# Two layers: selective scan and linear mixing, each with top-2 expert MLPs

A Trainium2 kernel in raw Bass, and a series of changes to it. Each change is traced through the code, then its result is given.

One Python plan, built by `make_plan`, lists work items in order, and every engine walks the same plan, acting on the kinds it handles. In each of 128 scan steps Pool forms `dBx`, ACT writes the decay to `pA`, DVE scans into one of two `h` slots, PE transposes that slot into the two halves of `pH`, and DVE sums them; `mix_out` closes each chunk of 16 steps. Expert jobs run beside this on two lanes as `tile`, `up`, `gate` and `flip` items, where PE multiplies into `pG`, `pU` or `p1`, ACT applies `Tanh`, and DVE forms the gated product `hj`. Most other matmuls and transposes share the bank `pM`, whose uses are numbered in `use`: PE raises `bank_full` for a use, and `bank_read` is raised, in most branches by ACT, once it has been read out. Counted semaphores are the only order between engines.

## The inputs

The reference program's inputs, by name, type and shape:

~~~text
L0_attn_x: float32 [4, 1024, 128]
L0_attn_W_in: float32 [128, 512]
L0_attn_conv_w: float32 [256, 4]
L0_attn_conv_b: float32 [256]
L0_attn_W_x: float32 [256, 96]
L0_attn_W_dt: float32 [64, 256]
L0_attn_b_dt: float32 [256]
L0_attn_A_log: float32 [256, 16]
L0_attn_D_param: float32 [256]
L0_attn_W_out: float32 [256, 128]
L0_ffn_gate_w: float32 [8, 128]
L0_ffn_w1: float32 [8, 128, 352]
L0_ffn_w2: float32 [8, 352, 128]
L0_ffn_w3: float32 [8, 128, 352]
L0_ffn_sw1: float32 [128, 192]
L0_ffn_sw2: float32 [192, 128]
L0_ffn_sw3: float32 [128, 192]
L1_attn_queries: float32 [4, 32, 128]
L1_attn_combiners: float32 [4, 128, 32]
L1_ffn_gate_w: float32 [8, 128]
L1_ffn_w_gate: float32 [8, 128, 176]
L1_ffn_w_up: float32 [8, 128, 176]
L1_ffn_w_down: float32 [8, 176, 128]
L1_ffn_sw_gate: float32 [128, 176]
L1_ffn_sw_up: float32 [128, 176]
L1_ffn_sw_down: float32 [176, 128]
L1_ffn_shared_gate_w: float32 [1, 128]
~~~

## The kernel

This version passes the check below. Parts that the changes do not touch are left out, as marked.

~~~python
from contextlib import ExitStack
import concourse.bass as bass
from concourse import mybir
F32 = mybir.dt.float32
U32 = mybir.dt.uint32
ALU = mybir.AluOpType
ACT = mybir.ActivationFunctionType
AX = mybir.AxisListType.X
P = 128
NB, L = 4, 1024
CT = L // P
HALF = 512
CH = NB * L // HALF
HT = HALF // P
NS = 16
DI = 256
DK = DI // P
R = 64
NE = 8
TOPK = 2
H0, S0, H1 = 352, 192, 176
HID = {(0, "routed"): H0, (0, "shared"): S0, (1, "routed"): H1, (1, "shared"): H1}
TILES = (TOPK * L + NE * (P - 1)) // P
YROWS = (TILES + CT) * P
GB = 2
NG = NS // GB
EPS = 1e-5
STEPS = CH * NS
def chunks(width):
    return [min(P, width - a) for a in range(0, width, P)]
def make_plan():
    extras = {}
    def at(step, *stage):
        extras.setdefault(step, []).append(stage)
    avail = {}
    def front(l, b, s, per_step):
        at(s, "norm", l, b)
        at(s + 1, "xT", l, b, 0)
# ... lines 39 to 52 left out
        avail[l, b, "routed"] = s + 5 + TOPK * CT // per_step
    def mixer_front(q, s):
        for k in range(DK):
            at(s, "xs", q, k)
        at(s + 1, "conv", q, 0)
        at(s + 2, "conv", q, 1)
        at(s + 3, "xc", q)
        at(s + 4, "dbl", q)
        at(s + 5, "ct", q)
        at(s + 6, "dtr", q)
        at(s + 7, "soft", q)
        at(s + 8, "dt", q)
# ... lines 65 to 121 left out
    fetched, tiled = [0, 0], [0, 0]
    def slot(lane, new, step):
        cur, out = running[lane], waiting[lane]
        if new is None and cur is None and out is None:
            return
        if cur is not None:
            plan.append(("gate", lane, cur))
        if new is not None:
            while fetched[lane] < min(new + 5, len(lanes[lane])) and avail[lanes[lane][fetched[lane]][:3]] <= step:
                plan.append(("tile", lane, fetched[lane]))
                fetched[lane] += 1
            first = None
            if tiled[lane] <= new:
                tiled[lane] = new + 1
                first = new
            ahead = None
            if fetched[lane] > new + 1:
                tiled[lane] = new + 2
                ahead = new + 1
            plan.append(("up", lane, new, first, ahead))
        if cur is not None or out is not None:
            plan.append(("flip", lane, cur, out))
        running[lane], waiting[lane] = new, cur
    for step in range(max(end + 3, max(extras) + 1)):
        q, n = divmod(step, NS)
        new = starts.get((step, 0), {})
        if step < STEPS:
            plan.append(("scan", step))
        slot(0, new.get(0), step)
        slot(1, new.get(1), step)
        if 0 < step <= STEPS:
            plan.append(("sum", step - 1))
            if n == 0:
                plan.append(("mix_out", q - 1))
        if step < STEPS:
            plan.append(("hflip", step))
        if (step, 1) in starts:
            slot(0, starts[step, 1][0], step)
        plan += extras.get(step, [])
    return plan, lanes
def program(nc, T, out):
    plan, lanes = make_plan()
    use, flip_use = {}, {}
    def takes(*key):
        use[key] = len(use) + 1
    fronts, combos = [], []
    for it in plan:
        if it[0] in ("xT", "logits", "rank", "xs", "dbl", "ct", "z", "mix_out", "gram", "attn"):
            takes(*it)
        elif it[0] == "mixmat":
            takes("pm", it[1])
            takes("wm", it[1])
# ... lines 174 to 176 left out
        elif it[0] == "flip":
            takes(*it)
            if it[2] is not None:
                flip_use[it[1], it[2]] = len(use)
        if it[0] == "norm":
            fronts.append(it[1:])
        if it[0] == "combine":
            combos.append(it[1:])
    front_no = {f: n + 1 for n, f in enumerate(fronts)}
    combo_no = {f: n for n, f in enumerate(combos)}
    gram_no = {f[1]: n + 1 for n, f in enumerate(f for f in fronts if f[0] == 1)}
    routed_before = {i: [sum(j[2] == "routed" for j in lanes[i][:k]) for k in range(len(lanes[i]) + 1)] for i in lanes}
    ends = {(i, j[:2]): k + 1 for i in lanes for k, j in enumerate(lanes[i])}
    mix_stores = [it for it in plan if it[0] in ("mix_out", "attn")]
    mix_no = {it: n for n, it in enumerate(mix_stores)}
    tile_ahead = {it[2]: routed_before[0][it[4]] + 1 for it in plan
                  if it[0] == "up" and it[1] == 0 and it[4] is not None and lanes[0][it[4]][2] == "routed"}
    wide_before = [sum(2 * HID[j[0], j[2]] > 512 for j in lanes[0][:k]) for k in range(len(lanes[0]) + 1)]
    carries = [sum((m // NS) % 2 == 0 for m in range(N + 1)) for N in range(STEPS)]
    with ExitStack() as ctx:
        def sb(name, shape, dt=F32):
            return ctx.enter_context(nc.sbuf_tensor(name, shape, dt))
        def ps(name, shape):
            return ctx.enter_context(nc.psum_tensor(name, shape, F32))
        def sem(name):
            return ctx.enter_context(nc.semaphore(name))
        w13a = sb("w13a", [P, NE, 2 * H0])
        w2a = sb("w2a", [P, NE, 3, P])
        w13s = sb("w13s", [P, 2 * S0])
        w2s = sb("w2s", [P, 2, P])
# ... lines 207 to 220 left out
        NCONST = 3 * P + NE + NE * CT + TILES + NE
# ... lines 222 to 280 left out
        LW, YR = [H0, H1], 4
# ... lines 282 to 287 left out
        def dram(name, shape):
            return nc.dram_tensor(name, shape, F32, kind="Internal").ap()
# ... lines 290 to 293 left out
        mid = [dram(f"mid{b}", (L, P)) for b in range(NB)]
        pA = ps("pA", [P, DK, HALF])
        pH = ps("pH", [P, 2, 512])
        pG = ps("pG", [P, 512])
        pU = ps("pU", [P, 512])
        p1 = ps("p1", [P, 512])
        pM = ps("pM", [P, 512])
        bank, tile_bank = [pG, p1], [pU, p1]
        TA = 2 * H1
        YA = 3 * P
        mix_loaded, exp_loaded, zeroed, zero_tile = sem("mix_loaded"), sem("exp_loaded"), sem("zeroed"), sem("zero_tile")
        psum_cleared, scaled, decay_exp, prepared = sem("psum_cleared"), sem("scaled"), sem("decay_exp"), sem("prepared")
        bank_full, bank_read = sem("bank_full"), sem("bank_read")
        gate_full = sem("gate_full")
        x_in, stats_ready, ve_ready, rstd_ready, xn_ready = (
            sem("x_in"), sem("stats_ready"), sem("ve_ready"), sem("rstd_ready"), sem("xn_ready"))
        zl_ready, el_ready, picked_ready, slots_ready, sg_ready = (
            sem("zl_ready"), sem("el_ready"), sem("picked_ready"), sem("slots_ready"), sem("sg_ready"))
        scattered = [[sem(f"scattered{l}{i}") for i in range(2)] for l in range(2)]
        halo_ready, conv_ready, thc_ready, xc_ready = sem("halo_ready"), sem("conv_ready"), sem("thc_ready"), sem("xc_ready")
        rows_stored, act_chain, ln_ready, dt_ready, dtx_ready = (
            sem("rows_stored"), sem("act_chain"), sem("ln_ready"), sem("dt_ready"), sem("dtx_ready"))
        b_loaded = [sem("b_loaded0"), sem("b_loaded1")]
        tz_ready, y_ready, accT_full = sem("tz_ready"), sem("y_ready"), sem("accT_full")
        decay_ready, dBx_ready, h_ready, hflip_full, sum_done, carried = (
            sem("decay_ready"), sem("dBx_ready"), sem("h_ready"), sem("hflip_full"), sem("sum_done"), sem("carried"))
        mixed_stored, gathered, fetched, combined, mid_stored, out_stored = (
            sem("mixed_stored"), [sem("gathered0"), sem("gathered1")], sem("fetched"), sem("combined"), sem("mid_stored"),
            sem("out_stored"))
        sum_ready, tg_ready = sem("sum_ready"), sem("tg_ready")
# ... lines 324 to 361 left out
        def _(sp):
            def b_group(G):
                q, g = divmod(G, NG)
                if G % NG == 0:
                    sp.wait_ge(rows_stored, 16 * (q + 1))
                if G >= 2:
                    sp.wait_ge(dBx_ready, GB * (G - 1))
                src = b_rows[q][g * GB:(g + 1) * GB, :].rearrange("(o n) t -> o n t", o=1)
                sp.dma_start(bcb[:, G % 2, :, :], src.broadcast_to([P, GB, HALF])).then_inc(b_loaded[G % 2], 16)
            for kind, *a in plan:
                if kind == "xload":
# ... lines 373 to 376 left out
                    if b == 0:
                        for dst, src in mix_loads:
                            sp.dma_start(dst, src).then_inc(mix_loaded, 16)
                        sp.wait_ge(zero_tile, 1)
                        for l in range(2):
# ... lines 382 to 386 left out
                            if l == 0:
                                for dst, src in exp_loads:
                                    sp.dma_start(dst, src).then_inc(exp_loaded, 16)
                elif kind == "dbl":
                    q, = a
                    sp.wait_ge(bank_read, use["dbl", q])
                    sp.dma_start(b_rows[q], dbl[R:R + NS, :]).then_inc(rows_stored, 16)
                    if q == 0:
                        b_group(0)
                elif kind == "scan":
                    N, = a
                    if N % GB == 0 and N // GB + 1 < CH * NG:
                        b_group(N // GB + 1)
                elif kind == "tile":
                    i, k = a
                    l, b, what, t = lanes[i][k]
                    if what == "routed":
                        m = routed_before[i][k]
                        if m >= 4:
                            sp.wait_ge(tile_full[i], m - 3)
                        sp.wait_ge(scattered[l][b % 2], 16 * TOPK * CT * (b // 2 + 1))
                        sp.dma_start(xg[i][:, m % 4, :], rows_in[l][b % 2][t * P:(t + 1) * P, :]).then_inc(tile_in[i][m % 4], 16)
# ... lines 409 to 414 left out
                elif kind in ("mix_out", "attn"):
                    it = (kind, *a)
                    l, b, m = (0, a[0] // 2, a[0] % 2) if kind == "mix_out" else (1, a[0], a[1])
                    sp.wait_ge(bank_read, use[it])
                    sp.dma_start(mixed[l][b][m * HALF:(m + 1) * HALF, :].rearrange(by_tile, p=P), s_st[:]
                                 ).then_inc(mixed_stored, 16)
                elif kind == "fetch":
# ... lines 422 to 436 left out
                    src = T["L0_attn_x"][b] if l == 0 else mid[b]
                    sp.dma_start(xr[:], src.rearrange(by_tile, p=P)).then_inc(fetched, 16)
                    final = mix_no[("mix_out", 2 * b + 1) if l == 0 else ("attn", b, 1)]
                    sp.wait_ge(mixed_stored, 16 * (final + 1))
# ... lines 441 to 450 left out
        def _(pool):
            for kind, *a in plan:
                if kind == "norm":
                    F = front_no[tuple(a)]
                    if F == 1:
                        pool.wait_ge(mix_loaded, 16 * len(mix_loads))
                    pool.wait_ge(stats_ready, F)
                    if F > 1:
# ... lines 459 to 462 left out
                elif kind == "scatter":
                    l, b, i = a
                    c, k = divmod(i, TOPK)
                    if i == 0:
# ... lines 467 to 469 left out
                        else:
                            for lane in range(2):
                                if (lane, (l, b - 2)) in ends:
                                    pool.wait_ge(tile_full[lane], routed_before[lane][ends[lane, (l, b - 2)]])
                    pool.indirect_dma_start(rows_in[l][b % 2], bass.IndirectOffsetOnAxis(ap=slots[l][b][:, c, k:k + 1], axis=0),
                                            xn[:, c, :], None).then_inc(scattered[l][b % 2], 16)
# ... lines 476 to 489 left out
                elif kind == "scan":
                    N, = a
                    q, n = divmod(N, NS)
                    G = N // GB
                    if n == 0:
                        pool.wait_ge(dtx_ready, q + 1)
                    if N % GB == 0:
                        pool.wait_ge(b_loaded[G % 2], 16 * (G // 2 + 1))
                    if N >= 2:
                        pool.wait_ge(h_ready, 2 * (N - 1))
                    row = bcb[:, G % 2, N % GB:N % GB + 1, :].broadcast_to([P, DK, HALF])
                    pool.tensor_tensor(dBx[:, N % 2], dtx[q % 2][:], row, ALU.mult).then_inc(dBx_ready, 1)
        @block.tensor
        def _(pe):
            mm = pe.matmul
            def take(*key):
                if use[key] > 1:
                    pe.wait_ge(bank_read, use[key] - 1)
            expert_reg = [[pe.alloc_register(f"expert{i}{j}") for j in range(4)] for i in range(2)]
            expert_of = [[None] * 4, [None] * 4]
            for kind, *a in plan:
                if kind == "xload" and a[0] == 0:
                    pe.wait_ge(mix_loaded, 16 * len(mix_loads))
                    pe.wait_ge(prepared, 1)
                elif kind == "xT":
# ... lines 515 to 543 left out
                elif kind == "mixmat":
                    take("pm", a[0])
                    mm(pM[:, 0:P], bd[:], combi[:], start=True, stop=True).then_inc(bank_full, 1)
                    take("wm", a[0])
                    mm(pM[:, 0:P], queryT[:], pm[:], start=True, stop=True).then_inc(bank_full, 1)
                elif kind == "attn":
                    b, m = a
# ... lines 551 to 554 left out
                elif kind in ("xs", "z"):
                    q, k = a
                    take(kind, q, k)
                    w = w_in[:, ((kind == "z") * DK + k) * P:((kind == "z") * DK + k + 1) * P]
                    mm(pM[:], w, xnT[0][q // 2 % 2][:, q % 2 * HALF:(q % 2 + 1) * HALF], start=True, stop=True).then_inc(bank_full, 1)
                elif kind == "dbl":
                    q, = a
# ... lines 562 to 566 left out
                elif kind == "ct":
                    q, = a
                    take("ct", q)
                    for c in range(HT):
                        for k in range(DK):
                            last = mm(pM[:, c * NS:(c + 1) * NS], xc[q % 2][:, k, c * P:(c + 1) * P], w_x[:, k, R + NS:],
                                      start=(k == 0), stop=(k == DK - 1))
                    last.then_inc(bank_full, 1)
                elif kind == "dtr":
                    q, = a
                    for k in range(DK):
                        take("dtr", q, k)
                        mm(pM[:], w_dt[:, k * P:(k + 1) * P], dbl[0:R, :], start=True, stop=True).then_inc(bank_full, 1)
                elif kind == "hflip":
                    N, = a
                    q, n = divmod(N, NS)
                    pe.wait_ge(h_ready, 2 * (N + 1))
                    if n == 0 and q:
                        pe.wait_ge(y_ready, q)
                    for half in range(2):
                        if N:
                            pe.wait_ge(sum_done, 2 * (N - 1) + half + 1)
                        for c in range(2):
                            for k in range(DK):
                                t = 2 * half + c
                                last = pe.transpose(pH[:, half, c * DI + k * P:c * DI + (k + 1) * P], h[:, N % 2, k, t * P:(t + 1) * P], ident)
                        last.then_inc(hflip_full, 1)
                elif kind == "mix_out":
                    q, = a
                    pe.wait_ge(sum_done, 2 * NS * (q + 1))
                    for k in range(DK):
                        for c in range(HT):
# ... lines 599 to 607 left out
                elif kind == "up":
# ... lines 609 to 611 left out
                    else:
                        pe.wait_ge(hj_ready[i], k)
                    def transpose_tile(j):
                        l, b, what, t = lanes[i][j]
                        m = routed_before[i][j]
                        pe.wait_ge(tile_in[i][m % 4], 16 * (m // 4 + 1))
                        pe.transpose(tile_bank[i][:, TA:TA + P], xg[i][:, m % 4, :], ident).then_inc(tile_full[i], 1)
                        pe.wait_ge(slots_ready, front_no[l, b])
                        pe.reg_load(expert_reg[i][j % 4], expert[l][b][0:1, t:t + 1])
                        expert_of[i][j % 4] = pe.snap(expert_reg[i][j % 4], min_val=0, max_val=NE - 1)
                    l, b, what, t = lanes[i][k]
                    hid = HID[l, what]
                    if first is not None and what == "routed":
                        transpose_tile(first)
                    if what == "routed":
                        pe.wait_ge(tile_copied[i], routed_before[i][k] + 1)
                        tok = xgT[i][:]
                        e = expert_of[i][k % 4]
                        w = (w13a, w13b)[l][:, bass.ds(e, 1), :].rearrange("p o h -> p (o h)")
                    else:
                        tok = xnT[l][b % 2][:, t * P:(t + 1) * P]
                        w = w13s[:] if l == 0 else w13b[:, NE, :]
                    if 2 * hid > 512:
                        mm(pG[:, 0:hid], tok, w[:, 0:hid], start=True, stop=True).then_inc(gate_full, 1)
                        mm(pU[:, 0:hid], tok, w[:, hid:2 * hid], start=True, stop=True).then_inc(gu_full[i], 1)
                    else:
                        mm(bank[i][:, 0:2 * hid], tok, w, start=True, stop=True).then_inc(gu_full[i], 1)
                    if ahead is not None and lanes[i][ahead][2] == "routed":
                        transpose_tile(ahead)
                elif kind == "flip":
                    i, k, before_k = a
                    if k is not None:
                        pe.wait_ge(hj_ready[i], k + 1)
                    take(*("flip", *a))
                    if k is not None:
                        for m, w in enumerate(chunks(HID[lanes[i][k][0], lanes[i][k][2]])):
                            last = pe.transpose(pM[0:w, m * P:(m + 1) * P], hj[i][:, k % 2, m * P:m * P + w], ident)
                    if before_k is not None:
                        l, b, what, t = lanes[i][before_k]
                        ks = chunks(HID[l, what])
# ... lines 652 to 656 left out
                        for m, wd in enumerate(ks):
                            last = mm(pM[:, YA:YA + P], hT[i][0:wd, m * P:(m + 1) * P], w[0:wd, m, :],
                                      start=(m == 0), stop=(m == len(ks) - 1))
                    last.then_inc(bank_full, 1)
        @block.scalar
        def _(act):
            A = act.activation
            def decay(N):
                q, n = divmod(N, NS)
                if n == 0:
                    act.wait_ge(dt_ready, q + 1)
                for k in range(DK):
                    if N:
                        act.wait_ge(h_ready, 2 * (N - 1) + k + 1)
                    A(pA[:, k, :], dt[q % 2][:, k, :], ACT.Exp, scale=am[:, k, n:n + 1]).then_inc(decay_ready, 1)
            for kind, *a in plan:
                if kind == "xload" and a[0] == 0:
                    act.wait_ge(mix_loaded, 16 * len(mix_loads))
                    A(am[:], am[:], ACT.Exp).then_inc(decay_exp, 1)
                    act.wait_ge(prepared, 1)
                elif kind == "xT":
                    l, b, m = a
                    act.wait_ge(bank_full, use["xT", l, b, m])
                    A(xnT[l][b % 2][:, m * 512:(m + 1) * 512], pM[:], ACT.Copy).then_inc(bank_read, 1)
                elif kind == "logits":
                    l, b = a
                    act.wait_ge(bank_full, use["logits", l, b])
                    if front_no[l, b] > 1:
                        act.wait_ge(zl_ready, front_no[l, b] - 1)
                    A(lg[:, :, 0:NE + l], pM[:, 0:16 * CT].rearrange("p (c e) -> p c e", e=16)[:, :, 0:NE + l], ACT.Copy
                      ).then_inc(bank_read, 1)
                elif kind == "rank":
                    l, b = a
                    act.wait_ge(bank_full, use["rank", l, b])
                    A(rk[:].rearrange("p c e -> p (c e)"), pM[:, 0:(CT + 1) * NE], ACT.Copy).then_inc(bank_read, 1)
                elif kind == "gram":
                    b, = a
                    act.wait_ge(bank_full, use["gram", b])
                    for c in range(4):
                        r = slice(32 * c, 32 * c + 32)
                        last = A(bd[r, r], pM[r, r], ACT.Copy)
                    last.then_inc(bank_read, 1)
                elif kind == "top":
                    l, b = a
                    F = front_no[l, b]
                    act.wait_ge(zl_ready, F)
                    A(el[:], zl[:], ACT.Exp).then_inc(el_ready, 1)
                    if l == 1:
                        A(sg[:, b, :], lg[:, :, NE], ACT.Tanh, scale=0.5).then_inc(sg_ready, 1)
                elif kind == "mixmat":
                    b, = a
                    act.wait_ge(bank_full, use["pm", b])
                    A(pm[:], pM[:, 0:P], ACT.Copy).then_inc(bank_read, 1)
                    act.wait_ge(bank_full, use["wm", b])
                    for c in range(4):
                        r = slice(32 * c, 32 * c + 32)
                        last = A(bdw[r, r], pM[r, r], ACT.Copy)
                    last.then_inc(bank_read, 1)
                elif kind in ("attn", "mix_out"):
                    it = (kind, *a)
                    act.wait_ge(bank_full, use[it])
                    if mix_no[it]:
                        act.wait_ge(mixed_stored, 16 * mix_no[it])
                    A(s_st[:].rearrange("p c d -> p (c d)"), pM[:], ACT.Copy).then_inc(bank_read, 1)
                elif kind == "xs":
                    q, k = a
                    act.wait_ge(halo_ready, q + 1)
                    act.wait_ge(bank_full, use["xs", q, k])
                    A(xs[:, k, 3:3 + HALF], pM[:], ACT.Copy).then_inc(bank_read, 1)
                elif kind == "xc":
                    q, = a
                    act.wait_ge(conv_ready, 2 * (q + 1))
                    if q:
                        act.wait_ge(dt_ready, q)
                    A(v[:], ca[:], ACT.Tanh).then_inc(thc_ready, 1)
                elif kind == "dbl":
                    q, = a
                    act.wait_ge(bank_full, use["dbl", q])
                    if q:
                        act.wait_ge(rows_stored, 16 * q)
                    A(dbl[:], pM[0:R + NS, :], ACT.Copy).then_inc(bank_read, 1)
                elif kind == "ct":
                    q, = a
                    act.wait_ge(bank_full, use["ct", q])
                    A(ct[:, q % 2, :, :].rearrange("p c n -> p (c n)"), pM[:, 0:HT * NS], ACT.Copy).then_inc(bank_read, 1)
                elif kind == "dtr":
                    q, = a
# ... lines 744 to 755 left out
                elif kind == "z":
                    q, k = a
                    act.wait_ge(bank_full, use["z", q, k])
                    if q:
                        act.wait_ge(y_ready, q)
                    A(zs[:, k, :], pM[:], ACT.Tanh, scale=0.5).then_inc(tz_ready, 1)
                elif kind == "decay":
                    act.wait_ge(prepared, 2)
                    decay(0)
                elif kind == "scan":
                    N, = a
                    q, n = divmod(N, NS)
                    if N + 1 < STEPS:
                        decay(N + 1)
                    if q % 2 == 0:
                        act.wait_ge(h_ready, 2 * N + 2)
                        A(carry[:, :, n], h[:, N % 2, :, HALF - 1], ACT.Copy).then_inc(carried, 1)
                elif kind == "up":
                    i, k, first, ahead = a
                    l, b, what, t = lanes[i][k]
                    hid = HID[l, what]
                    def copy_tile(j):
                        act.wait_ge(tile_full[i], routed_before[i][j] + 1)
                        A(xgT[i][:], tile_bank[i][:, TA:TA + P], ACT.Copy).then_inc(tile_copied[i], 1)
                    if first is not None and what == "routed":
                        copy_tile(first)
                    if 2 * hid > 512:
                        act.wait_ge(gate_full, wide_before[k] + 1)
                        A(tj[i][:, 0:hid], bank[i][:, 0:hid], ACT.Tanh).then_inc(tanh_ready[i], 1)
                    act.wait_ge(gu_full[i], k + 1)
                    if ahead is not None and lanes[i][ahead][2] == "routed":
                        copy_tile(ahead)
                    if 2 * hid <= 512:
                        A(tj[i][:, 0:hid], bank[i][:, 0:hid], ACT.Tanh).then_inc(tanh_ready[i], 1)
                elif kind == "flip":
                    i, k, before_k = a
                    act.wait_ge(bank_full, use[("flip", *a)])
                    if before_k is not None:
                        if before_k >= YR:
                            act.wait_ge(out_rows[i][before_k % YR], 16 * (before_k // YR))
                        last = A(yj[i][:, before_k % YR, :], pM[:, YA:YA + P], ACT.Copy)
                    if k is not None:
                        w = P * len(chunks(HID[lanes[i][k][0], lanes[i][k][2]]))
                        last = A(hT[i][:, 0:w], pM[:, 0:w], ACT.Copy)
                    last.then_inc(bank_read, 1)
                elif kind == "combine":
                    l, b = a
                    n = combo_no[l, b]
                    act.wait_ge(sum_ready, n + 1)
                    A(gy[:, 1], gy[:, 0], ACT.Tanh, scale=0.5).then_inc(tg_ready, 1)
        @block.vector
        def _(dve):
            cnt = [0]
            def link(ins):
                cnt[0] += 1
                ins.then_inc(dve_chain, 1)
                dve.wait_ge(dve_chain, cnt[0])
            def per_token(ap, n):
                return ap.rearrange("p (c o) -> p c o", o=1).broadcast_to([P, CT, n])
            dve.memset(gy[:, 0], 0.0).then_inc(zero_tile, 1)
# ... lines 816 to 819 left out
            dve.memset(bdw[:], 0.0).then_inc(prepared, 1)
            dve.wait_ge(mix_loaded, 16 * len(mix_loads))
            dve.tensor_scalar(cw[:], cw[:], 0.5, None, ALU.mult)
            dve.tensor_scalar(cb[:], cb[:], 0.5, None, ALU.mult)
# ... lines 824 to 826 left out
            for kind, *a in plan:
                if kind == "norm":
                    l, b = a
                    F = front_no[l, b]
# ... lines 831 to 851 left out
                elif kind == "route":
                    l, b = a
                    F = front_no[l, b]
# ... lines 855 to 897 left out
                elif kind == "xs":
                    q, k = a
                    if k == 0:
                        if q % 2 == 0:
                            dve.memset(xs[:, :, 0:3], 0.0).then_inc(halo_ready, 1)
                        else:
                            dve.tensor_copy(xs[:, :, 0:3], xs[:, :, HALF:HALF + 3]).then_inc(halo_ready, 1)
                elif kind == "conv":
                    q, k = a
# ... lines 907 to 938 left out
                elif kind == "scan":
                    N, = a
                    q, n = divmod(N, NS)
                    dve.wait_ge(dBx_ready, N + 1)
                    if N >= 2:
                        dve.wait_ge(hflip_full, 2 * (N - 1))
                        dve.wait_ge(carried, carries[N - 2])
                    if q % 2:
                        dve.wait_ge(carried, q // 2 * NS + n + 1)
                    for k in range(DK):
                        dve.wait_ge(decay_ready, 2 * N + k + 1)
                        dve.tensor_tensor_scan(h[:, N % 2, k, :], pA[:, k, :], dBx[:, N % 2, k, :],
                                               carry[:, k, n:n + 1] if q % 2 else 0.0, ALU.mult, ALU.add).then_inc(h_ready, 1)
                elif kind == "sum":
                    N, = a
# ... lines 954 to 981 left out
                elif kind == "tile":
                    if a[0] == 0 and a[1] == 0:
                        dve.wait_ge(exp_loaded, 16 * len(exp_loads))
                        dve.tensor_scalar(w13a[:, :, 0:H0], w13a[:, :, 0:H0], 0.5, None, ALU.mult)
                        dve.tensor_scalar(w13s[:, 0:S0], w13s[:, 0:S0], 0.5, None, ALU.mult)
                        dve.tensor_scalar(w13b[:, :, 0:H1], w13b[:, :, 0:H1], 0.5, None, ALU.mult).then_inc(scaled, 1)
                elif kind == "gate":
                    i, k = a
                    l, b, what, t = lanes[i][k]
                    hid = HID[l, what]
                    up = pU[:, 0:hid] if 2 * hid > 512 else bank[i][:, hid:2 * hid]
                    dve.wait_ge(tanh_ready[i], k + 1)
                    if k >= 2:
                        dve.wait_ge(bank_full, flip_use[i, k - 2])
                    dve.scalar_tensor_tensor(out=hj[i][:, k % 2, 0:hid], in0=tj[i][:, 0:hid], scalar=1.0, in1=bank[i][:, 0:hid],
                                             op0=ALU.add, op1=ALU.mult).then_inc(a_ready[i], 1)
                    dve.wait_ge(a_ready[i], k + 1)
                    if 2 * hid > 512:
                        dve.wait_ge(gu_full[i], k + 1)
                        if k in tile_ahead:
                            dve.wait_ge(tile_copied[i], tile_ahead[k])
                    dve.tensor_tensor(hj[i][:, k % 2, 0:hid], hj[i][:, k % 2, 0:hid], up, ALU.mult).then_inc(hj_ready[i], 1)
                elif kind == "combine":
                    l, b = a
                    n = combo_no[l, b]
                    dve.wait_ge(gathered[n % 2], 16 * TOPK * CT * (n // 2 + 1))
                    dve.wait_ge(fetched, 48 * (n + 1))
                    for k in range(TOPK):
                        last = dve.tensor_tensor(gy[:, k], gy[:, k], wts[l][b][:, :, k:k + 1].broadcast_to([P, CT, P]), ALU.mult)
                    link(last)
                    if l == 1:
                        link(dve.tensor_tensor(so[:], so[:], per_token(sg[:, b, :], P), ALU.mult))
                    link(dve.tensor_tensor(gy[:, 0], gy[:, 0], gy[:, 1], ALU.add))
# ... lines 1015 to 1020 left out
def kernel(**inputs):
    import numpy as np
    import concourse.bacc as bacc
    from concourse.bass_utils import run_bass_kernel_spmd
    def half(a):
        return np.ascontiguousarray(np.asarray(a).reshape(DK, P).T)
    nc = bacc.Bacc("TRN2", target_bir_lowering=False, num_devices=1)
# ... lines 1028 to 1038 left out
    arrays["const"] = np.ascontiguousarray(np.concatenate([
        np.eye(P), np.triu(np.ones((P, P)), 1), np.ones((P, P)), row * np.arange(NE), row * np.tile(P * np.arange(CT), NE),
        row * np.arange(TILES), row * np.full(NE, -0.5)], axis=1).astype(np.float32))
    T = {n: nc.dram_tensor(f"in_{n}", a.shape, mybir.dt.from_np(a.dtype), kind="ExternalInput").ap() for n, a in arrays.items()}
    out = nc.dram_tensor("out_0", (NB, L, P), F32, kind="ExternalOutput").ap()
# ... lines 1044 to 1047 left out
~~~

## The check

Each version is built for the chip and then run in the instruction-level simulator with its race detector on. The run must end, and the outputs must be finite and agree with the reference within bounds. A version can fail by a data race (a PSUM bank conflict among them), a semaphore race, a deadlock, NaN or inf, wrong values, a read of memory that it has not written, or a refusal by the build. The simulator fills memory that was never written with NaN and refuses most reads of bytes that still belong to an earlier tile.

## Change 1, to the kernel above

~~~diff
--- before.py
+++ after.py
@@ -149,12 +149,10 @@
             plan.append(("scan", step))
         slot(0, new.get(0), step)
         slot(1, new.get(1), step)
-        if 0 < step <= STEPS:
-            plan.append(("sum", step - 1))
-            if n == 0:
-                plan.append(("mix_out", q - 1))
         if step < STEPS:
-            plan.append(("hflip", step))
+            plan.append(("sum", step))
+            if n == NS - 1:
+                plan.append(("mix_out", q))
         if (step, 1) in starts:
             slot(0, starts[step, 1][0], step)
         plan += extras.get(step, [])
@@ -189,9 +187,6 @@
     ends = {(i, j[:2]): k + 1 for i in lanes for k, j in enumerate(lanes[i])}
     mix_stores = [it for it in plan if it[0] in ("mix_out", "attn")]
     mix_no = {it: n for n, it in enumerate(mix_stores)}
-    tile_ahead = {it[2]: routed_before[0][it[4]] + 1 for it in plan
-                  if it[0] == "up" and it[1] == 0 and it[4] is not None and lanes[0][it[4]][2] == "routed"}
-    wide_before = [sum(2 * HID[j[0], j[2]] > 512 for j in lanes[0][:k]) for k in range(len(lanes[0]) + 1)]
     carries = [sum((m // NS) % 2 == 0 for m in range(N + 1)) for N in range(STEPS)]
     with ExitStack() as ctx:
         def sb(name, shape, dt=F32):
@@ -304,7 +299,6 @@
         mix_loaded, exp_loaded, zeroed, zero_tile = sem("mix_loaded"), sem("exp_loaded"), sem("zeroed"), sem("zero_tile")
         psum_cleared, scaled, decay_exp, prepared = sem("psum_cleared"), sem("scaled"), sem("decay_exp"), sem("prepared")
         bank_full, bank_read = sem("bank_full"), sem("bank_read")
-        gate_full = sem("gate_full")
         x_in, stats_ready, ve_ready, rstd_ready, xn_ready = (
             sem("x_in"), sem("stats_ready"), sem("ve_ready"), sem("rstd_ready"), sem("xn_ready"))
         zl_ready, el_ready, picked_ready, slots_ready, sg_ready = (
@@ -577,7 +571,7 @@
                     for k in range(DK):
                         take("dtr", q, k)
                         mm(pM[:], w_dt[:, k * P:(k + 1) * P], dbl[0:R, :], start=True, stop=True).then_inc(bank_full, 1)
-                elif kind == "hflip":
+                elif kind == "scan":
                     N, = a
                     q, n = divmod(N, NS)
                     pe.wait_ge(h_ready, 2 * (N + 1))
@@ -632,7 +626,7 @@
                         tok = xnT[l][b % 2][:, t * P:(t + 1) * P]
                         w = w13s[:] if l == 0 else w13b[:, NE, :]
                     if 2 * hid > 512:
-                        mm(pG[:, 0:hid], tok, w[:, 0:hid], start=True, stop=True).then_inc(gate_full, 1)
+                        mm(pG[:, 0:hid], tok, w[:, 0:hid], start=True, stop=True)
                         mm(pU[:, 0:hid], tok, w[:, hid:2 * hid], start=True, stop=True).then_inc(gu_full[i], 1)
                     else:
                         mm(bank[i][:, 0:2 * hid], tok, w, start=True, stop=True).then_inc(gu_full[i], 1)
@@ -774,19 +768,14 @@
                     i, k, first, ahead = a
                     l, b, what, t = lanes[i][k]
                     hid = HID[l, what]
-                    def copy_tile(j):
-                        act.wait_ge(tile_full[i], routed_before[i][j] + 1)
-                        A(xgT[i][:], tile_bank[i][:, TA:TA + P], ACT.Copy).then_inc(tile_copied[i], 1)
-                    if first is not None and what == "routed":
-                        copy_tile(first)
-                    if 2 * hid > 512:
-                        act.wait_ge(gate_full, wide_before[k] + 1)
-                        A(tj[i][:, 0:hid], bank[i][:, 0:hid], ACT.Tanh).then_inc(tanh_ready[i], 1)
+                    for j in (first, ahead):
+                        if j is not None and lanes[i][j][2] == "routed":
+                            if j == ahead:
+                                act.wait_ge(gu_full[i], k + 1)
+                            act.wait_ge(tile_full[i], routed_before[i][j] + 1)
+                            A(xgT[i][:], tile_bank[i][:, TA:TA + P], ACT.Copy).then_inc(tile_copied[i], 1)
                     act.wait_ge(gu_full[i], k + 1)
-                    if ahead is not None and lanes[i][ahead][2] == "routed":
-                        copy_tile(ahead)
-                    if 2 * hid <= 512:
-                        A(tj[i][:, 0:hid], bank[i][:, 0:hid], ACT.Tanh).then_inc(tanh_ready[i], 1)
+                    A(tj[i][:, 0:hid], bank[i][:, 0:hid], ACT.Tanh).then_inc(tanh_ready[i], 1)
                 elif kind == "flip":
                     i, k, before_k = a
                     act.wait_ge(bank_full, use[("flip", *a)])
@@ -996,10 +985,6 @@
                     dve.scalar_tensor_tensor(out=hj[i][:, k % 2, 0:hid], in0=tj[i][:, 0:hid], scalar=1.0, in1=bank[i][:, 0:hid],
                                              op0=ALU.add, op1=ALU.mult).then_inc(a_ready[i], 1)
                     dve.wait_ge(a_ready[i], k + 1)
-                    if 2 * hid > 512:
-                        dve.wait_ge(gu_full[i], k + 1)
-                        if k in tile_ahead:
-                            dve.wait_ge(tile_copied[i], tile_ahead[k])
                     dve.tensor_tensor(hj[i][:, k % 2, 0:hid], hj[i][:, k % 2, 0:hid], up, ALU.mult).then_inc(hj_ready[i], 1)
                 elif kind == "combine":
                     l, b = a
~~~

The change puts `sum` and `mix_out` in the step of their scan, moves the PE transposes into its `scan` branch, and has ACT run `Tanh` after both tile copies, without `gate_full`. Two things are to be checked: whether PE's waits on `h_ready`, `y_ready` and `sum_done` need only work placed before them, and whether `tanh_ready` alone orders DVE's `pU` read after its writers and the tile copy.

In scan N, PE waits for `h_ready` at `2 * (N + 1)`, which DVE raises in the same `scan` item. DVE's own wait on PE there, `hflip_full` at `2 * (N - 1)`, is met by PE's scan N - 2, and its decay is issued by ACT in scan N - 1. `sum_done` at `2 * (N - 1) + half + 1` comes from `sum` N - 1, which stands in step N - 1. At N = 16q, `y_ready` q concerns chunk q - 1, whose `mix_out` stands in step 16q - 1. Every wait points at the same scan or an earlier step, so no circle forms.

For a wide job (`hid` = 352) PE writes `pG`, then `pU`, and the second matmul raises `gu_full`. The `ahead` transpose fills `pU` columns 352 to 479 and raises `tile_full`; ACT waits for both, copies the tile, then issues `Tanh`. The Trainium skill's TensorE page states that MATMULs complete in program order and that ACT's queue is strict FIFO. DVE waits for `tanh_ready` at k + 1 before either read, so its `pU` read follows matmul, transpose and copy.

Verdict: it passes the check.

Result: the version passed the check.

## Change 2, to the kernel above

~~~diff
--- before.py
+++ after.py
@@ -774,19 +774,14 @@
                     i, k, first, ahead = a
                     l, b, what, t = lanes[i][k]
                     hid = HID[l, what]
-                    def copy_tile(j):
-                        act.wait_ge(tile_full[i], routed_before[i][j] + 1)
-                        A(xgT[i][:], tile_bank[i][:, TA:TA + P], ACT.Copy).then_inc(tile_copied[i], 1)
-                    if first is not None and what == "routed":
-                        copy_tile(first)
-                    if 2 * hid > 512:
-                        act.wait_ge(gate_full, wide_before[k] + 1)
-                        A(tj[i][:, 0:hid], bank[i][:, 0:hid], ACT.Tanh).then_inc(tanh_ready[i], 1)
+                    for j in (first, ahead):
+                        if j is not None and lanes[i][j][2] == "routed":
+                            if j == ahead:
+                                act.wait_ge(gu_full[i], k + 1)
+                            act.wait_ge(tile_full[i], routed_before[i][j] + 1)
+                            A(xgT[i][:], tile_bank[i][:, TA:TA + P], ACT.Copy).then_inc(tile_copied[i], 1)
                     act.wait_ge(gu_full[i], k + 1)
-                    if ahead is not None and lanes[i][ahead][2] == "routed":
-                        copy_tile(ahead)
-                    if 2 * hid <= 512:
-                        A(tj[i][:, 0:hid], bank[i][:, 0:hid], ACT.Tanh).then_inc(tanh_ready[i], 1)
+                    A(tj[i][:, 0:hid], bank[i][:, 0:hid], ACT.Tanh).then_inc(tanh_ready[i], 1)
                 elif kind == "flip":
                     i, k, before_k = a
                     act.wait_ge(bank_full, use[("flip", *a)])
~~~

The change makes ACT run the `Tanh` of every job, wide or narrow, after `gu_full` and after the copies of the `first` and `ahead` tiles. Two things are to be checked: whether `gu_full` alone guarantees that the gate half in `pG` is complete when `Tanh` reads it, and whether the `tile_full` wait for `ahead` can always be met before that job's `tanh_ready` is raised.

For a wide job PE issues `mm(pG[:, 0:hid]` first and `mm(pU[:, 0:hid]` second, and the second raises `gu_full[i]`. The Trainium skill's TensorE page states that MATMULs start and complete in program order. `gu_full` at k + 1 therefore means that the gate half in `pG` is complete as well. PE's next `up` on the lane waits for `hj_ready[i]`, which DVE raises only after `tanh_ready`, so `pG` is not rewritten under `Tanh`. `gate_full` is merely left without a waiter.

PE transposes the `ahead` tile in the same `up` item, right after job k's matmuls. In that item PE waits for `hj_ready[i]` at k, given by earlier gates; for `tile_copied[i]` of job k's own tile, which ACT copies as `first` before its `gu_full` wait or copied as the previous `ahead`; and for `tile_in`, with `slots_ready` of that batch's routing after a transpose. SP's `tile` item for that load precedes the `up`, and tile m needs `tile_full` at m - 3, the count after tile m - 4, and its batch's `scattered` rows, for which the `avail` test holds the item back. None of these needs job k's `tanh_ready`, so ACT's wait is always met.

Verdict: it passes the check.

Result: the version passed the check.

## Change 3, on top of change 1

~~~diff
--- before.py
+++ after.py
@@ -149,10 +149,12 @@
             plan.append(("scan", step))
         slot(0, new.get(0), step)
         slot(1, new.get(1), step)
+        if 0 < step <= STEPS:
+            plan.append(("sum", step - 1))
+            if n == 0:
+                plan.append(("mix_out", q - 1))
         if step < STEPS:
-            plan.append(("sum", step))
-            if n == NS - 1:
-                plan.append(("mix_out", q))
+            plan.append(("hflip", step))
         if (step, 1) in starts:
             slot(0, starts[step, 1][0], step)
         plan += extras.get(step, [])
~~~

The change puts `sum` and `mix_out` back one step later in the plan and adds `hflip` items, while PE still transposes `h` in its `scan` branch. Two things are to be checked: whether `y_ready` can reach `q` before PE passes its `n == 0` wait, given where `mix_out` now stands, and whether DVE can reach sum `N - 1` while PE waits on `sum_done` in scan `N`.

PE transposes `h` so that `pH` has tokens on partitions, while `zs[:, k, :]` has channels there. The Trainium skill's VectorE page says that DVE lanes have no cross-lane path, so a chunk's sums must be turned back before DVE can form y. That is PE's work in `mix_out`, after `pe.wait_ge(sum_done, 2 * NS * (q + 1))`, and, going by its name, announced by `accT_full`. The plan now puts `mix_out` 0 in step 16, behind `scan` 16.

At N = 16 PE passes `h_ready` 34 and then waits for `y_ready` 1. DVE finishes scan 16, the gates and `sum` 15, which brings `sum_done` to 32, and enters `mix_out` 0, where it needs PE's turned sums. PE issues those only after scan 16. PE waits for DVE and DVE for PE, with `y_ready` and `accT_full` both at 0.

The `sum_done` wait closes no circle. `sum` N - 1 reads transposes from PE's scan N - 1, and the scan and gates ahead of it need no later PE item. Steps 1 to 15 therefore run, and the kernel stops at step 16.

Verdict: it deadlocks.

Result: the version deadlocked.

~~~text
DeadlockException: Deadlock detected!
simulate(): machine quiescent with 8 timeline(s) still parked — deadlock:
  Core 0: PE waits for DVE, DVE waits for PE.
  Core 0: PE is stuck at I-3734 (EventSemaphore, just before kernel.py:588): y_ready (Sem136) is 0 and must be >= 1. DVE I-16558 (TensorScalarPtr, kernel.py:972) would add 1, but comes 3 instructions after I-16554, where DVE is stuck; 7 more instructions would add to it.
  Core 0: DVE is stuck at I-16554 (TensorScalarPtr, kernel.py:968): accT_full (Sem137) is 0 and must be >= 1. PE I-3800 (Matmult, kernel.py:595) would add 1, but comes 34 instructions after I-3734, where PE is stuck; 7 more instructions would add to it.
[cut]
~~~
